# First version of a fused three-layer gated GNN, layer norm, graph attention and layer norm kernel, written in raw engine blocks with a software pipeline over the batch

A Trainium2 kernel in raw Bass, reviewed for correctness before it was run.

## The reference

~~~python
import numpy as np
import jax
import jax.numpy as jnp
def _softmax(x, axis=-1):
    return jax.nn.softmax(x, axis=axis)
def _gelu(x):
    return jax.nn.gelu(x, approximate=True)
def _silu(x):
    return jax.nn.silu(x)
def _sigmoid(x):
    return jax.nn.sigmoid(x)
def _layernorm(x, axis=-1, eps=1e-05):
    m = jnp.mean(x, axis=axis, keepdims=True)
    v = jnp.var(x, axis=axis, keepdims=True)
    return (x - m) / jnp.sqrt(v + eps)
def _scatter_add(tgt, idx, src, axis=0):
    return tgt.at[idx].add(src)
def _segment_sum(src, seg, n):
    return jax.ops.segment_sum(src, seg, n)
kernel_name = 'mk_adj_resnorm_d2_adj_r2_d4aa5c'
def setup_inputs(seed: int=0):
    np.random.seed(seed)
    _w = jnp.asarray
    def _rec_inputs():
        import jax
        import jax.numpy as jnp
        _gk = jax.random.key(seed)
        x = -0.0002928 + 1 * jax.random.normal(jax.random.fold_in(_gk, 1), (16, 512, 128), jnp.float32)
        _a = jax.random.bernoulli(jax.random.fold_in(_gk, 2), 0.015625, (16, 512, 512))
        adj = _a.astype(jnp.int32)
        return (x, adj)
    x, adj = _rec_inputs()
    def _L0_gnn_setup():
        import jax, jax.numpy as jnp
        import numpy as np
        OUT = 128
        NUM_LAYERS = 3
        def _gru_cell(inp, h, w_ih, w_hh, b_ih, b_hh):
            gi = inp @ w_ih.T + b_ih
            gh = h @ w_hh.T + b_hh
            i_r, i_z, i_n = jnp.split(gi, 3, axis=-1)
            h_r, h_z, h_n = jnp.split(gh, 3, axis=-1)
            r = jax.nn.sigmoid(i_r + h_r)
            z = jax.nn.sigmoid(i_z + h_z)
            n = jnp.tanh(i_n + r * h_n)
            return (1.0 - z) * n + z * h
        key = jax.random.key(seed)
        ks = jax.random.split(key, 8)
        B, N, D = (32, 256, 128)
        x = jax.random.normal(ks[0], (B, N, D), dtype=jnp.float32)
        adj = jax.random.randint(ks[1], (B, N, N), 0, 2, dtype=jnp.int32)
        s = 1.0 / np.sqrt(OUT)
        weight = jax.random.uniform(ks[2], (NUM_LAYERS, OUT, OUT), jnp.float32, -s, s)
        w_ih = jax.random.uniform(ks[3], (3 * OUT, OUT), jnp.float32, -s, s)
        w_hh = jax.random.uniform(ks[4], (3 * OUT, OUT), jnp.float32, -s, s)
        b_ih = jax.random.uniform(ks[5], (3 * OUT,), jnp.float32, -s, s)
        b_hh = jax.random.uniform(ks[6], (3 * OUT,), jnp.float32, -s, s)
        return {'x': x, 'adj': adj, 'weight': weight, 'w_ih': w_ih, 'w_hh': w_hh, 'b_ih': b_ih, 'b_hh': b_hh}
    _L0_gnn_all = _L0_gnn_setup()
    _L0_gnn_in = {k: v for k, v in _L0_gnn_all.items() if k in ('weight', 'w_ih', 'w_hh', 'b_ih', 'b_hh')}
    del _L0_gnn_all
    def _L1_gnn_setup():
        import jax, jax.numpy as jnp
        import numpy as np
        B, N, F_IN, F_OUT = (8, 1024, 128, 128)
        ALPHA = 0.2
        NEG_BIG = -9000000000000000.0
        key = jax.random.key(seed)
        k1, k2, k3, k4 = jax.random.split(key, 4)
        x = jax.random.normal(k1, (B, N, F_IN), dtype=jnp.float32)
        adj = jax.random.randint(k2, (B, N, N), 0, 2, dtype=jnp.int32)
        gain = 1.414
        lim_W = gain * np.sqrt(6.0 / (F_IN + F_OUT))
        W = jax.random.uniform(k3, (F_IN, F_OUT), dtype=jnp.float32, minval=-lim_W, maxval=lim_W)
        lim_a = gain * np.sqrt(6.0 / (2 * F_OUT + 1))
        a = jax.random.uniform(k4, (2 * F_OUT, 1), dtype=jnp.float32, minval=-lim_a, maxval=lim_a)
        return {'x': x, 'adj': adj, 'W': W, 'a': a}
    _L1_gnn_all = _L1_gnn_setup()
    _L1_gnn_in = {k: v for k, v in _L1_gnn_all.items() if k in ('W', 'a')}
    del _L1_gnn_all
    return {'x': x, 'adj': adj, 'L0_gnn_weight': _L0_gnn_in['weight'], 'L0_gnn_w_ih': _L0_gnn_in['w_ih'], 'L0_gnn_w_hh': _L0_gnn_in['w_hh'], 'L0_gnn_b_ih': _L0_gnn_in['b_ih'], 'L0_gnn_b_hh': _L0_gnn_in['b_hh'], 'L1_gnn_W': _L1_gnn_in['W'], 'L1_gnn_a': _L1_gnn_in['a']}
def reference(x, adj, L0_gnn_weight, L0_gnn_w_ih, L0_gnn_w_hh, L0_gnn_b_ih, L0_gnn_b_hh, L1_gnn_W, L1_gnn_a):
    import jax
    import jax.numpy as jnp
    def _L0_gnn_ref(x, adj, weight, w_ih, w_hh, b_ih, b_hh):
        import jax, jax.numpy as jnp
        import numpy as np
        OUT = 128
        NUM_LAYERS = 3
        def _gru_cell(inp, h, w_ih, w_hh, b_ih, b_hh):
            gi = inp @ w_ih.T + b_ih
            gh = h @ w_hh.T + b_hh
            i_r, i_z, i_n = jnp.split(gi, 3, axis=-1)
            h_r, h_z, h_n = jnp.split(gh, 3, axis=-1)
            r = jax.nn.sigmoid(i_r + h_r)
            z = jax.nn.sigmoid(i_z + h_z)
            n = jnp.tanh(i_n + r * h_n)
            return (1.0 - z) * n + z * h
        A = (adj != 0).astype(x.dtype)
        h = x
        L = weight.shape[0]
        for i in range(L):
            m = jnp.einsum('bnd,de->bne', h, weight[i])
            aggr = jnp.einsum('bst,bsd->btd', A, m)
            h = _gru_cell(aggr, h, w_ih, w_hh, b_ih, b_hh)
        return h
    def _L1_gnn_ref(x, adj, W, a):
        import jax, jax.numpy as jnp
        import numpy as np
        B, N, F_IN, F_OUT = (8, 1024, 128, 128)
        ALPHA = 0.2
        NEG_BIG = -9000000000000000.0
        h = jnp.einsum('bnf,fo->bno', x, W)
        a1 = a[:F_OUT, 0]
        a2 = a[F_OUT:, 0]
        s1 = h @ a1
        s2 = h @ a2
        e = jax.nn.leaky_relu(s1[:, :, None] + s2[:, None, :], negative_slope=ALPHA)
        att = jnp.where(adj > 0, e, jnp.float32(NEG_BIG))
        att = jax.nn.softmax(att, axis=1)
        h_prime = jnp.einsum('bij,bjo->bio', att, h)
        return jax.nn.elu(h_prime)
    x = _layernorm(x + _L0_gnn_ref(x, adj, L0_gnn_weight, L0_gnn_w_ih, L0_gnn_w_hh, L0_gnn_b_ih, L0_gnn_b_hh), axis=-1)
    x = _layernorm(x + _L1_gnn_ref(x, adj, L1_gnn_W, L1_gnn_a), axis=-1)
    return x
_drawn_inputs = setup_inputs
def setup_inputs(seed=0):
    import zlib
    import numpy as np
    out = dict(_drawn_inputs(seed))
    spreads = {}
    factors = {}
    for name, (base, spread) in spreads.items():
        noise = np.random.default_rng([zlib.crc32(name.encode()), seed]).standard_normal(out[name].shape)
        drawn = base * np.exp(spread * noise) if base else spread * noise
        out[name] = jnp.asarray(drawn.astype(out[name].dtype))
    for name, factor in factors.items():
        out[name] = (out[name] * factor).astype(out[name].dtype)
    return out
~~~

## The kernel

A first version; none has passed the check yet.

The kernel keeps several batch elements in flight: iteration t runs layer 2 of batch t-2, layer 1 of batch t-1, layer 0 of batch t, and the attention block of batch t-3. Each layer's weight is folded with `w_ih` beforehand, activations stay transposed, and matmuls use a high and a low float32r part to keep near-fp32 accuracy at the faster rate. Sigmoids become tanh of half the argument. The softmax mask is added in PSUM by a matmul of the non-edges with a diagonal of -2^53. Inside the trips, hand-overs between engines are counted by semaphores, with values computed from the loop index.

~~~python
from contextlib import ExitStack
import concourse.bass as bass
from concourse import mybir
def gnn_gat_kernel(nc, x, adj, weight, w_ih, w_hh, b_ih, b_hh, gat_w, gat_a, out):
    f32, f32r, bf16, i32 = mybir.dt.float32, mybir.dt.float32r, mybir.dt.bfloat16, mybir.dt.int32
    ALU, ACT = mybir.AluOpType, mybir.ActivationFunctionType
    B, N, D = x.shape
    P = 128
    NT = N // P
    LAYERS = weight.shape[0]
    GATES = 3
    RING = 5
    LAG = LAYERS
    BIG = float(2 ** 53)
    ALPHA = 0.2
    EPS = 1e-5
    def is_int(t):
        return not isinstance(t, bass.RuntimeValue)
    def has_layer(t, k):
        return not is_int(t) or 0 <= t - k < B
    def has_gat(t):
        return not is_int(t) or 0 <= t - LAG < B
    def has_nat(t, k):
        return not is_int(t) or 1 <= t <= B
    def slot(t, k):
        q = LAYERS * t - LAYERS + (LAYERS - 1 - k)
        if is_int(t):
            q += (1 if t == 0 else 0) - (1 if t == B + 1 else 0)
        return q
    def turn(t, k):
        return 2 * t - 2 + k
    def split_count(t, k):
        return 2 * t + (1 - k)
    x_t = x.rearrange("b (s p) d -> b p s d", p=P)
    adj_t = adj.rearrange("b (s p) n -> b p s n", p=P)
    out_t = out.rearrange("b (s p) d -> b p s d", p=P)
    ctx = ExitStack()
    with ctx:
        def sb(name, shape, dt=f32):
            return ctx.enter_context(nc.sbuf_tensor(name, shape, dt))
        def sem(name):
            return ctx.enter_context(nc.semaphore(name))
        ident = sb("ident", [P, P])
        ident_r = sb("ident_r", [P, P], f32r)
        mask_eye = sb("mask_eye", [P, P], bf16)
        w_nat = sb("w_nat", [P, LAYERS, D])
        wih_nat = sb("wih_nat", [P, GATES, D])
        whh_nat = sb("whh_nat", [P, GATES, D])
        rows = sb("rows", [8, P])
        cols = sb("cols", [P, 8])
        w_T = sb("w_T", [P, LAYERS, D])
        wih_T = sb("wih_T", [P, GATES * D])
        gatw = sb("gatw", [P, D])
        gatw_T = sb("gatw_T", [P, D])
        a_wide = sb("a_wide", [P, 2, P])
        whh_hi = sb("whh_hi", [P, GATES * D], f32r)
        whh_lo = sb("whh_lo", [P, GATES * D], f32r)
        wc_hi = sb("wc_hi", [P, LAYERS, GATES * D], f32r)
        wc_lo = sb("wc_lo", [P, LAYERS, GATES * D], f32r)
        wa1_hi = sb("wa1_hi", [P, P], f32r)
        wa1_lo = sb("wa1_lo", [P, P], f32r)
        wa2x4 = sb("wa2x4", [P, D])
        half_b = sb("half_b", [P, GATES])
        tick = sb("tick", [P, 8])
        eps = sb("eps", [P, NT])
        minus_half = sb("minus_half", [P, NT])
        x_nat = sb("x_nat", [P, NT, D])
        x_res = sb("x_res", [P, NT, D])
        adj_in = sb("adj_in", [P, NT, N], i32)
        edge = sb("edge", [P, RING, NT, N], f32r)
        off = sb("off", [P, RING, NT, N], bf16)
        hT = sb("hT", [P, LAYERS + 1, N])
        hT_hi = sb("hT_hi", [P, LAYERS, N], f32r)
        hT_lo = sb("hT_lo", [P, LAYERS, N], f32r)
        h_nat = sb("h_nat", [P, LAYERS, 2, NT * D], f32r)
        agg_hi = sb("agg_hi", [P, N], f32r)
        agg_lo = sb("agg_lo", [P, N], f32r)
        hn = sb("hn", [P, N])
        tr = sb("tr", [P, N])
        tz = sb("tz", [P, N])
        t1 = sb("t1", [P, N])
        t2 = sb("t2", [P, N])
        nn = sb("nn", [P, N])
        dd = sb("dd", [P, N])
        ee = sb("ee", [P, N])
        y1 = sb("y1", [P, NT, D])
        y2 = sb("y2", [P, NT, D])
        stats = sb("stats", [P, 2, NT, 6])
        mv = sb("mv", [P, 2, NT, 2])
        var_eps = sb("var_eps", [P, 2, NT])
        rstd = sb("rstd", [P, 2, NT])
        x1 = sb("x1", [P, NT, D])
        x1T_hi = sb("x1T_hi", [P, N], f32r)
        x1T_lo = sb("x1T_lo", [P, N], f32r)
        s2_junk = sb("s2_junk", [P, NT, D])
        s2x4 = sb("s2x4", [P, NT])
        relu4 = sb("relu4", [P, 2, N])
        neg_e = sb("neg_e", [P, 2, N])
        neg_max = sb("neg_max", [P, NT])
        prob = sb("prob", [P, NT, N])
        col_sum = sb("col_sum", [P, NT])
        inv_sum = sb("inv_sum", [P, NT])
        x1_div = sb("x1_div", [P, NT, D])
        yT = sb("yT", [P, N])
        elu_q = sb("elu_q", [P, NT * D])
        elu_e = sb("elu_e", [P, NT * D])
        res = sb("res", [P, NT * D])
        out_nat = sb("out_nat", [P, NT, D])
        def bank(name, n=512, dt=f32):
            return ctx.enter_context(nc.psum_tensor(name, [P, n], dt))
        p_agg = bank("p_agg")
        p_hn = bank("p_hn")
        p_r = bank("p_r")
        p_z = bank("p_z")
        p_in = bank("p_in")
        p_turn = bank("p_turn", 2 * N, f32r)
        p_gat = bank("p_gat")
        p_xT = p_turn[:, 0:N].bitcast(f32)
        p_odd = p_turn[:, N:2 * N].bitcast(f32)
        p_score = [p_gat[:, :], p_odd]
        const_in = sem("const_in")
        made_ident = sem("made_ident")
        made_const = sem("made_const")
        const_turned = sem("const_turned")
        const_kept = sem("const_kept")
        const_mul = sem("const_mul")
        const_hi = sem("const_hi")
        const_lo = sem("const_lo")
        x_in = sem("x_in")
        x_res_in = sem("x_res_in")
        adj_loaded = sem("adj_loaded")
        edge_made = sem("edge_made")
        off_made = sem("off_made")
        x_hi_made = sem("x_hi_made")
        x_lo_made = sem("x_lo_made")
        xT_turned = sem("xT_turned")
        xT_kept = sem("xT_kept")
        xT_hi_made = sem("xT_hi_made")
        xT_lo_made = sem("xT_lo_made")
        agg_done = sem("agg_done")
        agg_hi_made = sem("agg_hi_made")
        agg_lo_made = sem("agg_lo_made")
        hn_done = sem("hn_done")
        hn_kept = sem("hn_kept")
        r_done = sem("r_done")
        in_done = sem("in_done")
        z_done = sem("z_done")
        r_tanh = sem("r_tanh")
        z_tanh = sem("z_tanh")
        t1_made = sem("t1_made")
        t2_made = sem("t2_made")
        n_tanh = sem("n_tanh")
        d_made = sem("d_made")
        e_made = sem("e_made")
        h_made = sem("h_made")
        h_hi_made = sem("h_hi_made")
        h_lo_made = sem("h_lo_made")
        nat_turned = sem("nat_turned")
        nat_kept = sem("nat_kept")
        h3_turned = sem("h3_turned")
        y1_made = sem("y1_made")
        y2_made = sem("y2_made")
        stats_made = sem("stats_made")
        var1_made = sem("var1_made")
        var2_made = sem("var2_made")
        eps_added = sem("eps_added")
        rstd1_made = sem("rstd1_made")
        rstd2_made = sem("rstd2_made")
        x1_made = sem("x1_made")
        x1T_turned = sem("x1T_turned")
        x1T_hi_made = sem("x1T_hi_made")
        x1T_lo_made = sem("x1T_lo_made")
        s2_made = sem("s2_made")
        score_done = sem("score_done")
        relu_done = sem("relu_done")
        nege_made = sem("nege_made")
        exp_done = sem("exp_done")
        inv_made = sem("inv_made")
        div_made = sem("div_made")
        att_done = sem("att_done")
        yT_kept = sem("yT_kept")
        gat_done = sem("gat_done")
        q_made = sem("q_made")
        elu_exp = sem("elu_exp")
        res_made = sem("res_made")
        out_made = sem("out_made")
        stored = sem("stored")
        block = ctx.enter_context(nc.Block())
        def run(eng, iteration):
            for t in range(LAG):
                iteration(t)
            with eng.Fori(LAG, B) as t:
                iteration(t)
            for t in range(B, B + LAG):
                iteration(t)
        @block.sync
        def _(sp):
            def load_adj(b):
                sp.dma_start(adj_in[:, :, :], adj_t[b]).then_inc(adj_loaded, 16)
            sp.dma_start(x_nat[:, :, :], x_t[0]).then_inc(x_in, 16)
            load_adj(0)
            loads = [(w_nat[:, :, :], weight.rearrange("l d e -> d l e")),
                     (wih_nat[:, :, :], w_ih.rearrange("(g p) e -> p g e", p=P)),
                     (whh_nat[:, :, :], w_hh.rearrange("(g p) e -> p g e", p=P)),
                     (rows[0:3, :], b_ih.rearrange("(g p) -> g p", p=P)),
                     (rows[3:6, :], b_hh.rearrange("(g p) -> g p", p=P)),
                     (rows[6:8, :], gat_a.rearrange("(g p) o -> g (p o)", p=P)),
                     (gatw[:, :], gat_w)]
            for dst, src in loads:
                sp.dma_start(dst, src).then_inc(const_in, 16)
            def store(b):
                sp.wait_ge(out_made, b + 1)
                sp.dma_start(out_t[b], out_nat[:, :, :]).then_inc(stored, 16)
            def iteration(t):
                if has_layer(t + 1, 0):
                    sp.wait_ge(xT_turned, t + 1)
                    sp.wait_ge(x_lo_made, t + 1)
                    sp.dma_start(x_nat[:, :, :], x_t[t + 1]).then_inc(x_in, 16)
                    sp.wait_ge(edge_made, t + 1)
                    sp.wait_ge(off_made, t + 1)
                    load_adj(t + 1)
                if has_gat(t + 1):
                    if not is_int(t) or t - LAG >= 0:
                        sp.wait_ge(y1_made, t - LAG + 1)
                    sp.dma_start(x_res[:, :, :], x_t[t + 1 - LAG]).then_inc(x_res_in, 16)
                if not is_int(t) or t - LAG >= 1:
                    store(t - LAG - 1)
            for t in range(LAG + 1):
                iteration(t)
            with sp.Fori(LAG + 1, B - 1) as t:
                iteration(t)
            for t in range(B - 1, B + LAG):
                iteration(t)
            store(B - 1)
            sp.wait_ge(stored, 16 * B)
        @block.gpsimd
        def _(pool):
            nc.gpsimd.memset(ident[:, :], 0.0).then_inc(made_ident, 1)
            nc.gpsimd.memset(mask_eye[:, :], 0.0).then_inc(made_ident, 1)
            pool.wait_ge(made_ident, 2)
            for m, v in ((ident, 1.0), (mask_eye, -BIG)):
                nc.gpsimd.affine_select(out=m[:, :], in_=m[:, :], compare_op=ALU.not_equal, fill=v, base=0,
                                        pattern=[[-1, P]], channel_multiplier=1).then_inc(made_ident, 1)
            nc.gpsimd.memset(minus_half[:, :], -0.5).then_inc(made_ident, 1)
            nc.gpsimd.memset(eps[:, :], EPS).then_inc(made_ident, 1)
            pool.wait_ge(made_ident, 6)
            def root(which, count):
                nc.gpsimd.tensor_tensor(var_eps[:, which, :], mv[:, which, :, 1], eps[:, :], ALU.add)\
                    .then_inc(eps_added, 1)
                pool.wait_ge(eps_added, count)
                return nc.gpsimd.tensor_tensor(rstd[:, which, :], var_eps[:, which, :], minus_half[:, :], ALU.pow)
            def iteration(t):
                b = t - LAG
                pool.wait_ge(var1_made, b + 1)
                root(0, 2 * b + 1).then_inc(rstd1_made, 1)
                pool.wait_ge(var2_made, b + 1)
                root(1, 2 * b + 2).then_inc(rstd2_made, 1)
            with pool.Fori(LAG, B + LAG) as t:
                iteration(t)
        @block.tensor
        def _(pe):
            def split_product(dst, w_hi, w_lo, r_hi, r_lo, start, stop):
                nc.tensor.matmul(dst, w_lo, r_hi, start=start, stop=False)
                nc.tensor.matmul(dst, w_hi, r_lo, start=False, stop=False)
                return nc.tensor.matmul(dst, w_hi, r_hi, start=False, stop=stop)
            pe.wait_ge(made_ident, 5)
            pe.wait_ge(const_in, 16 * 7)
            for k in range(LAYERS):
                nc.tensor.transpose(p_agg[:, k * P:(k + 1) * P], w_nat[:, k, :], ident[:, :])
            nc.tensor.transpose(p_agg[:, 3 * P:4 * P], gatw[:, :], ident[:, :]).then_inc(const_turned, 1)
            for g in range(GATES):
                nc.tensor.transpose(p_hn[:, g * P:(g + 1) * P], wih_nat[:, g, :], ident[:, :])
            nc.tensor.transpose(p_hn[:, 3 * P:3 * P + 8], rows[:, :], ident[0:8, 0:8]).then_inc(const_turned, 1)
            for g in range(GATES):
                last = nc.tensor.transpose(p_r[:, g * P:(g + 1) * P], whh_nat[:, g, :], ident[:, :])
            last.then_inc(const_turned, 1)
            pe.wait_ge(const_kept, 6)
            for k, dst in enumerate((p_z, p_in, p_gat)):
                nc.tensor.matmul(dst[:, 0:GATES * D], w_T[:, k, :], wih_T[:, :], start=True, stop=True)\
                    .then_inc(const_mul, 1)
            nc.tensor.matmul(p_xT[:, 0:P], gatw_T[:, :], a_wide[:, 0, :], start=True, stop=True)\
                .then_inc(const_mul, 1)
            nc.tensor.matmul(p_odd[:, 0:D], a_wide[:, 1, :], gatw_T[:, :], start=True, stop=True)\
                .then_inc(const_mul, 1)
            pe.wait_ge(const_hi, 6)
            pe.wait_ge(const_lo, 5)
            def layer(t, k):
                q, b = slot(t, k), t - k
                first = is_int(t) and q == 0
                if k == 0:
                    pe.wait_ge(x_hi_made, b + 1)
                    pe.wait_ge(x_lo_made, b + 1)
                    pe.wait_ge(edge_made, b + 1)
                else:
                    pe.wait_ge(nat_kept, turn(t if k == 1 else t - 1, k - 1) + 1)
                if not first:
                    pe.wait_ge(agg_lo_made, q)
                for s in range(NT):
                    for part in (1, 0):
                        last = nc.tensor.matmul(p_agg[:, :], h_nat[:, k, part, s * D:(s + 1) * D],
                                                edge[:, b % RING, s, :],
                                                start=(s == 0 and part == 1), stop=(s == NT - 1 and part == 0))
                last.then_inc(agg_done, 1)
                if k == 0:
                    pe.wait_ge(xT_hi_made, b + 1)
                    pe.wait_ge(xT_lo_made, b + 1)
                h = (hT_hi[:, k, :], hT_lo[:, k, :])
                def w(hi, lo, g):
                    return hi[:, g * D:(g + 1) * D], lo[:, g * D:(g + 1) * D]
                if not first:
                    pe.wait_ge(hn_kept, q)
                split_product(p_hn[:, :], *w(whh_hi, whh_lo, 2), *h, True, True).then_inc(hn_done, 1)
                if not first:
                    pe.wait_ge(r_tanh, q)
                split_product(p_r[:, :], *w(whh_hi, whh_lo, 0), *h, True, False)
                if not first:
                    pe.wait_ge(z_tanh, q)
                split_product(p_z[:, :], *w(whh_hi, whh_lo, 1), *h, True, False)
                pe.wait_ge(agg_hi_made, q + 1)
                pe.wait_ge(agg_lo_made, q + 1)
                a = (agg_hi[:, :], agg_lo[:, :])
                wc = (wc_hi[:, k, :], wc_lo[:, k, :])
                split_product(p_r[:, :], *w(*wc, 0), *a, False, True).then_inc(r_done, 1)
                if not first:
                    pe.wait_ge(t2_made, q)
                if k == LAYERS - 1 and (not is_int(t) or has_gat(t - 1)):
                    pe.wait_ge(res_made, t - 1 - LAG + 1)
                split_product(p_in[:, :], *w(*wc, 2), *a, True, True).then_inc(in_done, 1)
                split_product(p_z[:, :], *w(*wc, 1), *a, False, True).then_inc(z_done, 1)
            def to_nat(t, k):
                src = t - 1 if k == 0 else t
                pe.wait_ge(h_hi_made, split_count(src, k))
                pe.wait_ge(h_lo_made, split_count(src, k))
                if k == 0:
                    if not is_int(t) or t >= 2:
                        pe.wait_ge(nat_kept, turn(t - 1, 1) + 1)
                    else:
                        pe.wait_ge(xT_lo_made, t)
                else:
                    if has_layer(t, 0):
                        pe.wait_ge(xT_lo_made, t + 1)
                    pe.wait_ge(nat_kept, turn(t, 0) + 1)
                    if has_gat(t):
                        pe.wait_ge(nege_made, NT * (t - LAG) + NT)
                for part, src_T in ((0, hT_hi), (1, hT_lo)):
                    for s in range(NT):
                        last = nc.tensor.transpose(p_turn[:, part * N + s * P:part * N + (s + 1) * P],
                                                   src_T[:, k + 1, s * P:(s + 1) * P], ident_r[:, :])
                last.then_inc(nat_turned, 1)
            def iteration(t):
                b = t - LAG
                if has_gat(t):
                    pe.wait_ge(h_made, slot(t - 1, 2) + 1)
                    if not is_int(t) or b > 0:
                        pe.wait_ge(yT_kept, b)
                    for s in range(NT):
                        last = nc.tensor.transpose(p_gat[:, s * P:(s + 1) * P], hT[:, LAYERS, s * P:(s + 1) * P],
                                                   ident[:, :])
                    last.then_inc(h3_turned, 1)
                if has_layer(t, 2):
                    layer(t, 2)
                if has_nat(t, 0):
                    to_nat(t, 0)
                if has_gat(t):
                    pe.wait_ge(x1_made, b + 1)
                    for s in range(NT):
                        last = nc.tensor.transpose(p_gat[:, s * P:(s + 1) * P], x1[:, s, :], ident[:, :])
                    last.then_inc(x1T_turned, 1)
                if has_layer(t, 1):
                    layer(t, 1)
                if has_layer(t, 0):
                    pe.wait_ge(x_in, 16 * (t + 1))
                    if has_nat(t, 0):
                        pe.wait_ge(nat_kept, turn(t, 0) + 1)
                    for s in range(NT):
                        last = nc.tensor.transpose(p_xT[:, s * P:(s + 1) * P], x_nat[:, s, :], ident[:, :])
                    last.then_inc(xT_turned, 1)
                if has_gat(t):
                    pe.wait_ge(x1T_hi_made, b + 1)
                    pe.wait_ge(x1T_lo_made, b + 1)
                    pe.wait_ge(nat_kept, turn(t, 0) + 1) if has_nat(t, 0) else None
                    for j in range(NT):
                        if j >= 2:
                            pe.wait_ge(nege_made, NT * b + j - 1)
                        dst = p_score[j % 2]
                        split_product(dst, wa1_hi[:, :], wa1_lo[:, :], x1T_hi[:, :], x1T_lo[:, :], True, False)
                        for s in range(NT):
                            last = nc.tensor.matmul(dst[:, s * P:(s + 1) * P],
                                                    off[:, b % RING, s, j * P:(j + 1) * P], mask_eye[:, :],
                                                    start=False, stop=(s == NT - 1))
                        last.then_inc(score_done, 1)
                if has_layer(t, 0):
                    layer(t, 0)
                if has_nat(t, 1):
                    to_nat(t, 1)
                if has_gat(t):
                    pe.wait_ge(div_made, b + 1)
                    pe.wait_ge(exp_done, NT * b + NT)
                    pe.wait_ge(nege_made, NT * b + NT)
                    for j in range(NT):
                        last = nc.tensor.matmul(p_gat[:, :], x1_div[:, j, :], prob[:, j, :],
                                                start=(j == 0), stop=(j == NT - 1))
                    last.then_inc(att_done, 1)
                    pe.wait_ge(yT_kept, b + 1)
                    if has_layer(t, 0):
                        pe.wait_ge(t2_made, slot(t, 0) + 1)
                    for s in range(NT):
                        last = nc.tensor.matmul(p_in[:, s * D:(s + 1) * D], yT[:, s * P:(s + 1) * P], gatw[:, :],
                                                start=True, stop=True)
                    last.then_inc(gat_done, 1)
            run(pe, iteration)
        @block.scalar
        def _(act):
            act.wait_ge(const_turned, 1)
            nc.scalar.activation(w_T[:, :, :], p_agg[:, 0:3 * P].rearrange("p (l d) -> p l d", l=LAYERS),
                                 ACT.Identity).then_inc(const_kept, 1)
            nc.scalar.activation(gatw_T[:, :], p_agg[:, 3 * P:4 * P], ACT.Identity).then_inc(const_kept, 1)
            act.wait_ge(const_turned, 2)
            nc.scalar.activation(wih_T[:, :], p_hn[:, 0:GATES * D], ACT.Identity).then_inc(const_kept, 1)
            nc.scalar.activation(cols[:, :], p_hn[:, 3 * P:3 * P + 8], ACT.Identity).then_inc(const_kept, 1)
            act.wait_ge(const_turned, 3)
            nc.scalar.activation(whh_hi[:, :], p_r[:, 0:GATES * D], ACT.Identity).then_inc(const_hi, 1)
            for k, src in enumerate((p_z, p_in, p_gat)):
                act.wait_ge(const_mul, k + 1)
                nc.scalar.activation(wc_hi[:, k, :], src[:, 0:GATES * D], ACT.Identity).then_inc(const_hi, 1)
            act.wait_ge(const_mul, 4)
            nc.scalar.activation(wa1_hi[:, :], p_xT[:, 0:P], ACT.Identity).then_inc(const_hi, 1)
            act.wait_ge(const_mul, 5)
            nc.scalar.activation(wa2x4[:, :], p_odd[:, 0:D], ACT.Identity, scale=4.0).then_inc(const_hi, 1)
            act.wait_ge(made_const, 3)
            act.wait_ge(const_kept, 6)
            def agg_part(t, k):
                act.wait_ge(agg_done, slot(t, k) + 1)
                nc.scalar.activation(agg_hi[:, :], p_agg[:, :], ACT.Identity).then_inc(agg_hi_made, 1)
            def gates(t, k):
                q = slot(t, k)
                later = not (is_int(t) and q == 0)
                act.wait_ge(hn_done, q + 1)
                if later:
                    act.wait_ge(t1_made, q)
                nc.scalar.activation(hn[:, :], p_hn[:, :], ACT.Identity, bias=half_b[:, 2:3], scale=0.5)\
                    .then_inc(hn_kept, 1)
                act.wait_ge(r_done, q + 1)
                nc.scalar.activation(tr[:, :], p_r[:, :], ACT.Tanh, bias=half_b[:, 0:1], scale=0.5)\
                    .then_inc(r_tanh, 1)
                act.wait_ge(z_done, q + 1)
                if later:
                    act.wait_ge(e_made, q)
                nc.scalar.activation(tz[:, :], p_z[:, :], ACT.Tanh, bias=half_b[:, 1:2], scale=0.5)\
                    .then_inc(z_tanh, 1)
                act.wait_ge(t2_made, q + 1)
                if later:
                    act.wait_ge(h_made, q)
                nc.scalar.activation(nn[:, :], t2[:, :], ACT.Tanh, bias=cols[:, 2:3]).then_inc(n_tanh, 1)
            def keep_nat(t, k):
                act.wait_ge(nat_turned, turn(t, k) + 1)
                nc.scalar.activation(h_nat[:, k + 1, :, :], p_turn[:, :].bitcast(f32).rearrange("p (h n) -> p h n", h=2), ACT.Identity)\
                    .then_inc(nat_kept, 1)
            def iteration(t):
                b = t - LAG
                if has_layer(t, 2):
                    agg_part(t, 2)
                    gates(t, 2)
                if has_nat(t, 0):
                    keep_nat(t, 0)
                if has_gat(t):
                    act.wait_ge(x1T_turned, b + 1)
                    nc.scalar.activation(x1T_hi[:, :], p_gat[:, :], ACT.Identity).then_inc(x1T_hi_made, 1)
                if has_layer(t, 1):
                    agg_part(t, 1)
                    gates(t, 1)
                if has_layer(t, 0):
                    act.wait_ge(xT_turned, t + 1)
                    if not is_int(t) or t >= 1:
                        act.wait_ge(d_made, slot(t - 1, 0) + 1)
                    nc.scalar.activation(hT[:, 0, :], p_xT, ACT.Identity).then_inc(xT_kept, 1)
                    nc.scalar.activation(hT_hi[:, 0, :], p_xT, ACT.Identity).then_inc(xT_hi_made, 1)
                if has_gat(t):
                    act.wait_ge(s2_made, b + 1)
                    for j in range(NT):
                        act.wait_ge(score_done, NT * b + j + 1)
                        if j >= 2:
                            act.wait_ge(nege_made, NT * b + j - 1)
                        nc.scalar.activation(relu4[:, j % 2, :], p_score[j % 2], ACT.Relu,
                                             bias=s2x4[:, j:j + 1], scale=4.0).then_inc(relu_done, 1)
                        if j >= 1:
                            exp_tile(b, j - 1)
                    exp_tile(b, NT - 1)
                if has_layer(t, 0):
                    agg_part(t, 0)
                    gates(t, 0)
                if has_nat(t, 1):
                    keep_nat(t, 1)
                if has_gat(t):
                    act.wait_ge(att_done, b + 1)
                    nc.scalar.activation(yT[:, :], p_gat[:, :], ACT.Identity).then_inc(yT_kept, 1)
                    elu(t)
            def exp_tile(b, j):
                act.wait_ge(nege_made, NT * b + j + 1)
                nc.scalar.activation(prob[:, j, :], neg_e[:, j % 2, :], ACT.Exp, bias=neg_max[:, j:j + 1],
                                     scale=-1.0, accum_out=col_sum[:, j:j + 1]).then_inc(exp_done, 1)
            def elu(t):
                b = t - LAG
                act.wait_ge(gat_done, b + 1)
                nc.scalar.activation(elu_q[:, :], p_in[:, :], ACT.Relu, scale=-1.0).then_inc(q_made, 1)
                act.wait_ge(q_made, b + 1)
                nc.scalar.activation(elu_e[:, :], elu_q[:, :], ACT.Exp, scale=-1.0).then_inc(elu_exp, 1)
            run(act, iteration)
        @block.vector
        def _(dve):
            dve.wait_ge(made_ident, 5)
            nc.vector.tensor_copy(ident_r[:, :], ident[:, :]).then_inc(made_const, 1)
            dve.wait_ge(const_kept, 4)
            for g in range(2):
                nc.vector.tensor_copy(a_wide[:, g, :], cols[:, 6 + g:7 + g].broadcast_to([P, P]))\
                    .then_inc(const_kept, 1)
            nc.vector.tensor_tensor(t1[:, 0:2], cols[:, 0:2], cols[:, 3:5], ALU.add).then_inc(made_const, 1)
            nc.vector.tensor_scalar(half_b[:, 2:3], cols[:, 5:6], 0.5, None, ALU.mult)
            dve.wait_ge(made_const, 2)
            nc.vector.tensor_scalar(half_b[:, 0:2], t1[:, 0:2], 0.5, None, ALU.mult).then_inc(made_const, 1)
            dve.wait_ge(const_hi, 1)
            nc.vector.tensor_tensor(whh_lo[:, :], p_r[:, 0:GATES * D], whh_hi[:, :].bitcast(f32), ALU.subtract)\
                .then_inc(const_lo, 1)
            for k, src in enumerate((p_z, p_in, p_gat)):
                dve.wait_ge(const_hi, k + 2)
                nc.vector.tensor_tensor(wc_lo[:, k, :], src[:, 0:GATES * D], wc_hi[:, k, :].bitcast(f32),
                                        ALU.subtract).then_inc(const_lo, 1)
            dve.wait_ge(const_hi, 5)
            nc.vector.tensor_tensor(wa1_lo[:, :], p_xT[:, 0:P], wa1_hi[:, :].bitcast(f32), ALU.subtract)\
                .then_inc(const_lo, 1)
            dve.wait_ge(const_hi, 6)
            def agg_part(t, k):
                q = slot(t, k)
                dve.wait_ge(agg_hi_made, q + 1)
                nc.vector.tensor_tensor(agg_lo[:, :], p_agg[:, :], agg_hi[:, :].bitcast(f32), ALU.subtract)\
                    .then_inc(agg_lo_made, 1)
            def n_gate(t, k):
                q = slot(t, k)
                dve.wait_ge(hn_kept, q + 1)
                dve.wait_ge(r_tanh, q + 1)
                nc.vector.scalar_tensor_tensor(t1[:, :], tr[:, :], 1.0, hn[:, :], ALU.add, ALU.mult)\
                    .then_inc(t1_made, 1)
                dve.wait_ge(t1_made, q + 1)
                dve.wait_ge(in_done, q + 1)
                if not (is_int(t) and q == 0):
                    dve.wait_ge(n_tanh, q)
                nc.vector.tensor_tensor(t2[:, :], p_in[:, :], t1[:, :], ALU.add).then_inc(t2_made, 1)
            def finish(t, k):
                q = slot(t, k)
                dve.wait_ge(n_tanh, q + 1)
                if k == 0:
                    dve.wait_ge(xT_kept, t + 1)
                nc.vector.tensor_tensor(dd[:, :], hT[:, k, :], nn[:, :], ALU.subtract).then_inc(d_made, 1)
                dve.wait_ge(d_made, q + 1)
                dve.wait_ge(z_tanh, q + 1)
                nc.vector.scalar_tensor_tensor(ee[:, :], tz[:, :], 1.0, dd[:, :], ALU.add, ALU.mult)\
                    .then_inc(e_made, 1)
                dve.wait_ge(e_made, q + 1)
                nc.vector.scalar_tensor_tensor(hT[:, k + 1, :], ee[:, :], 0.5, nn[:, :], ALU.mult, ALU.add)\
                    .then_inc(h_made, 1)
                if k < LAYERS - 1:
                    dve.wait_ge(h_made, q + 1)
                    nc.vector.tensor_copy(hT_hi[:, k + 1, :], hT[:, k + 1, :]).then_inc(h_hi_made, 1)
                    dve.wait_ge(h_hi_made, split_count(t, k))
                    nc.vector.tensor_tensor(hT_lo[:, k + 1, :], hT[:, k + 1, :], hT_hi[:, k + 1, :].bitcast(f32),
                                            ALU.subtract).then_inc(h_lo_made, 1)
            def after_wait(n):
                nc.vector.memset(tick[:, n:n + 1], 0.0)
            def moments(which, src, count, done):
                for s in range(NT):
                    last = nc.vector.bn_stats(stats[:, which, s, :], src[:, s, :])
                last.then_inc(stats_made, 1)
                dve.wait_ge(stats_made, count)
                after_wait(which)
                for s in range(NT):
                    last = nc.vector.bn_aggr(mv[:, which, s, :], stats[:, which, s, :])
                last.then_inc(done, 1)
            def normalize(which, dst, src):
                for s in range(NT):
                    last = nc.vector.tensor_scalar(dst[:, s, :], src[:, s, :], mv[:, which, s, 0:1],
                                                   rstd[:, which, s:s + 1], ALU.subtract, ALU.mult)
                return last
            def elu_res(t):
                b = t - LAG
                dve.wait_ge(q_made, b + 1)
                nc.vector.scalar_tensor_tensor(res[:, :], p_in[:, :], 0.0, x1[:, :, :].rearrange("p s d -> p (s d)"),
                                               ALU.max, ALU.add).then_inc(res_made, 1)
            def norm2(t):
                b = t - LAG
                dve.wait_ge(elu_exp, b + 1)
                dve.wait_ge(res_made, b + 1)
                nc.vector.scalar_tensor_tensor(y2[:, :, :].rearrange("p s d -> p (s d)"), elu_e[:, :], -1.0, res[:, :],
                                               ALU.add, ALU.add).then_inc(y2_made, 1)
                dve.wait_ge(y2_made, b + 1)
                moments(1, y2, 2 * b + 2, var2_made)
            def finish2(t):
                b = t - LAG
                dve.wait_ge(rstd2_made, b + 1)
                if not is_int(b) or b >= 1:
                    dve.wait_ge(stored, 16 * b)
                normalize(1, out_nat, y2).then_inc(out_made, 1)
            def iteration(t):
                b = t - LAG
                if has_layer(t, 0):
                    dve.wait_ge(adj_loaded, 16 * (t + 1))
                    nc.vector.tensor_scalar(edge[:, t % RING, :, :], adj_in[:, :, :], 0.0, None, ALU.not_equal)\
                        .then_inc(edge_made, 1)
                if has_gat(t):
                    dve.wait_ge(h3_turned, b + 1)
                    dve.wait_ge(x_res_in, 16 * (b + 1))
                    nc.vector.tensor_tensor(y1[:, :, :], p_gat[:, :].rearrange("p (s d) -> p s d", s=NT),
                                            x_res[:, :, :], ALU.add).then_inc(y1_made, 1)
                if has_layer(t, 2):
                    agg_part(t, 2)
                if has_gat(t):
                    dve.wait_ge(y1_made, b + 1)
                    moments(0, y1, 2 * b + 1, var1_made)
                if has_layer(t, 0):
                    nc.vector.tensor_scalar(off[:, t % RING, :, :], adj_in[:, :, :], 0.0, None, ALU.is_le)\
                        .then_inc(off_made, 1)
                if has_gat(t):
                    dve.wait_ge(rstd1_made, b + 1)
                    normalize(0, x1, y1).then_inc(x1_made, 1)
                if has_layer(t, 2):
                    n_gate(t, 2)
                if has_layer(t, 0):
                    dve.wait_ge(x_in, 16 * (t + 1))
                    if not is_int(t) or t >= 1:
                        dve.wait_ge(agg_done, slot(t - 1, 0) + 1)
                    nc.vector.tensor_copy(h_nat[:, 0, 0, :].rearrange("p (s d) -> p s d", s=NT),
                                          x_nat[:, :, :]).then_inc(x_hi_made, 1)
                    dve.wait_ge(x_hi_made, t + 1)
                    nc.vector.tensor_tensor(h_nat[:, 0, 1, :].rearrange("p (s d) -> p s d", s=NT),
                                            x_nat[:, :, :],
                                            h_nat[:, 0, 0, :].bitcast(f32).rearrange("p (s d) -> p s d", s=NT),
                                            ALU.subtract).then_inc(x_lo_made, 1)
                if has_gat(t):
                    dve.wait_ge(x1T_hi_made, b + 1)
                    nc.vector.tensor_tensor(x1T_lo[:, :], p_gat[:, :], x1T_hi[:, :].bitcast(f32), ALU.subtract)\
                        .then_inc(x1T_lo_made, 1)
                if has_layer(t, 2):
                    finish(t, 2)
                if has_layer(t, 1):
                    agg_part(t, 1)
                if has_gat(t):
                    dve.wait_ge(x1_made, b + 1)
                    for s in range(NT):
                        last = nc.vector.tensor_tensor_reduce(s2_junk[:, s, :], x1[:, s, :], wa2x4[:, :], 1.0, 0.0,
                                                              ALU.mult, ALU.add, s2x4[:, s:s + 1])
                    last.then_inc(s2_made, 1)
                if has_layer(t, 1):
                    n_gate(t, 1)
                if has_layer(t, 0):
                    dve.wait_ge(xT_hi_made, t + 1)
                    nc.vector.tensor_tensor(hT_lo[:, 0, :], p_xT, hT_hi[:, 0, :].bitcast(f32), ALU.subtract)\
                        .then_inc(xT_lo_made, 1)
                if has_layer(t, 1):
                    finish(t, 1)
                if has_gat(t):
                    for j in range(NT):
                        dve.wait_ge(relu_done, NT * b + j + 1)
                        if j >= 2:
                            dve.wait_ge(exp_done, NT * b + j - 1)
                        after_wait(2 + j)
                        nc.vector.tensor_tensor_reduce(neg_e[:, j % 2, :], p_score[j % 2], relu4[:, j % 2, :],
                                                       -ALPHA, 3e38, ALU.add, ALU.min, neg_max[:, j:j + 1])\
                            .then_inc(nege_made, 1)
                if has_layer(t, 0):
                    agg_part(t, 0)
                if has_gat(t):
                    dve.wait_ge(exp_done, NT * b + NT)
                    nc.vector.reciprocal(inv_sum[:, :], col_sum[:, :]).then_inc(inv_made, 1)
                    dve.wait_ge(inv_made, b + 1)
                    for s in range(NT):
                        last = nc.vector.tensor_scalar(x1_div[:, s, :], x1[:, s, :], inv_sum[:, s:s + 1], None,
                                                       ALU.mult)
                    last.then_inc(div_made, 1)
                if has_layer(t, 0):
                    n_gate(t, 0)
                    finish(t, 0)
                if has_gat(t):
                    elu_res(t)
                    norm2(t)
                    finish2(t)
            run(dve, iteration)
_INS = ["x", "adj", "L0_gnn_weight", "L0_gnn_w_ih", "L0_gnn_w_hh", "L0_gnn_b_ih", "L0_gnn_b_hh", "L1_gnn_W",
        "L1_gnn_a"]
def kernel(**inputs):
    import numpy as _np
    import concourse.bacc as _bacc
    from concourse import mybir as _mybir
    from concourse.bass_utils import run_bass_kernel_spmd as _run
    nc = _bacc.Bacc("TRN2", target_bir_lowering=False, num_devices=1)
    arrays, args = {}, []
    for name in _INS:
        a = _np.ascontiguousarray(inputs[name])
        arrays[f"in_{name}"] = a
        args.append(nc.dram_tensor(f"in_{name}", a.shape, _mybir.dt.from_np(a.dtype), kind="ExternalInput").ap())
    shape = arrays["in_x"].shape
    args.append(nc.dram_tensor("out_0", shape, _mybir.dt.float32, kind="ExternalOutput").ap())
    gnn_gat_kernel(nc, *args)
    r = _run(nc, [arrays], core_ids=[0])
    return r.results[0]["out_0"]
~~~

## The check

The check is the build for the chip, then a run in the instruction-level simulator with its race detector on. The run must end, and the outputs must be finite and agree with the reference within bounds. The ways it can end:

A. it passes
B. a data race: two accesses to the same memory (SBUF, PSUM or DRAM) that nothing orders, a PSUM bank conflict among them
C. a semaphore race: a wait that different increments can meet, or an increment or clear that is not ordered with a wait and can change what the wait sees
D. deadlock or hang: instructions wait on each other for ever, whether the build finds the cycle, the simulator stops, or the run times out
E. NaN or inf turns up in an output or on the way
F. wrong values: finite, but they differ from the reference by more than the check allows
G. a read of memory that was never written or still holds another tile's data, or an access out of bounds
H. the build refuses the kernel: no space, an operand or instruction that the hardware rules do not allow, or a check of the builder such as low-precision accumulation
I. the chip stops the program with an error

## The review, before the run

**Counters.** `slot` gives 0 at t=0, then 1,2 at t=1 and 3,4,5 at t=2. At the end it gives 45,46 at t=16 and 47 at t=17, so all 48 layers are numbered in the order PE, ACT and DVE run them. `turn` runs 0..31. `split_count` gives 1 for (0,0), 2 for (1,1), 31 for (15,0) and 32 for (16,1), matching the order of `finish`. Runtime trips of 3..15 need no edge corrections. Waits such as `res_made` and `stored` only fall to 0 at t=3, which is harmless.

**p_in.** This bank is shared by the gates and the attention output, so the last trips matter.
- Layer 2 waits for `res_made`, and DVE's `elu_res` first waits for `q_made`. Both readers of the previous attention output are therefore done.
- The `gat` matmuls wait for `t2_made` only if `has_layer(t, 0)`.
- At t=16, `to_nat(16,1)` has waited for `h_hi_made` 32, which follows t2 of layer 1.
- At t=17, `x1T_lo_made` follows `n_gate(17,2)` on DVE.
- At t=18, `x1_made` follows `elu_res(17)`. All three are closed.

**p_turn, p_odd, p_xT.**
- `to_nat(t,1)` waits for `xT_lo_made`, `nat_kept` and all four `nege_made`.
- `to_nat(1,0)` waits for `xT_lo_made` 1.
- Scores wait for `nat_kept`. At t=17 that wait is skipped, but `layer(17,2)` already waited for `nat_kept` 32.

**p_gat.** Its uses go h3, y1, x1T, hi/lo, scores 0 and 2, attention, yT. Each step is tied by `x1_made`, `x1T_lo_made`, `nege_made` or `yT_kept`. ACT and DVE reads of one bank are always serialised, for instance by `agg_hi_made`, `xT_hi_made` and `relu_done`. The PSUM page of the Trainium skill makes two simultaneous readers a collision, so this matters.

**SBUF reuse.**
- `edge` slot t%5 last held batch t-5, read at t-3. `off` was last read at t-2. DVE has waited past both.
- `hn`, `tr`, `tz`, `t2` and `nn` are guarded by `t1_made`, `e_made`, `n_tanh` and `h_made`.
- `hT[3]` is rewritten only after `h3_turned`.
- `x_nat`, `adj_in`, `x_res` and `out_nat` each have one DMA in flight, with all readers waited for.
- `relu4`, `neg_e`, `prob` and `col_sum` are closed through `nege_made`, `exp_done` and `att_done`.
- Same-engine read-after-write carries a semaphore wait, for example `stats_made`, `t1_made`, `inv_made` and `q_made`.

**Semaphore order.** `const_kept` mixes ACT (four) and DVE (two), but DVE increments only after seeing 4. `const_in` is waited for at the full 112.

**Deadlock.** Walking one steady trip through PE, ACT, DVE, Pool and SP finds every wait pointing to earlier work. The store of batch b-1 needs only trip t-1's output.

**Space.** SBUF comes to about 193,800 bytes per partition. PSUM is exactly eight banks, with `p_turn` taking two.

**Numerics.**
- The GRU algebra gives n + z(h-n).
- `neg_e` is -(leaky(e) - 0.2·s2), and the shift is constant along the softmax axis.
- A fully masked column rounds to -2^53 everywhere and gives uniform weights, like the reference.
- The exp argument never exceeds 0, so no infinity appears. Variance is biased in both.
- All attention buffers are written before they are read.

**Least trust.** The score step rests on interfaces more than on ordering. `tensor_tensor_reduce` must scale before taking the min. The mask matmuls accumulate on quarters of a bank, with `stop` only on the last. `b % RING` indexes a matmul operand from a runtime value. Pool `ALU.pow` and float32r transposes are similar build-side questions. Dtypes and shapes agree in each, and nothing shown forbids them.

Chances: A 0.64, B 0.08, C 0.03, D 0.02, E 0.03, F 0.06, G 0.02, H 0.11, I 0.01.

Forecast: A

## The result

The version passed the check.

## Why

The run ended, its outputs agreed with the reference, and the race detector reported nothing. No run with a part left out is shown. The orderings and counts below are therefore read from the code, and every slip named here was not run.

**Layer numbering.** All gate semaphores compare against `slot(t, k)`. Trip 0 gives 0, trip 1 gives 1 and 2, trip 2 gives 3, 4 and 5, trip 16 gives 45 and 46, and trip 17 gives 47. That makes 48 layers, and each gate semaphore rises by one per layer. The line `q += (1 if t == 0 else 0) - (1 if t == B + 1 else 0)` repairs the two ends. Without the minus term, trip 17 would use 48. ACT would then wait for `agg_done` 49, which never comes, and the kernel would hang.

**The second bank of `p_turn`.** `p_odd` holds scores 1 and 3, and `to_nat(t, 1)` later overwrites it. In a middle trip, `layer(t, 0)` already waits for `agg_lo_made`, which DVE issues after all four `nege_made`. At t=16 there is no layer 0, and `h_hi_made` 32 precedes the `nege_made` steps on DVE. There `pe.wait_ge(nege_made, NT * (t - LAG) + NT)` alone protects score 3. Leaving it out would let the transposes overwrite a bank still being read.

**`p_in`.** The gates and the attention output share this bank. In a middle trip it is ordered twice in each direction:
- The output matmuls wait for `yT_kept`, which ACT issues after `gates(t, 0)` has waited for `t2_made`. PE also waits for `t2_made` directly.
- The next layer 2 waits for `res_made`. It also waits for `agg_lo_made`, which DVE issues after `elu_res` of the trip before.

**Accumulation groups.** `p_r` and `p_z` are both open before the aggregated half arrives, but each has its own 2 KiB bank. The PSUM page of the Trainium skill says a group's first matmul clears the written-bits of its whole bank on the quadrants it writes. Each group here fills a bank. Were they narrower and packed into one bank, the second group's first matmul would make the first group overwrite its partial sum. In the score step the split product opens the full bank, and the mask matmuls use `start=False` on quarters, so they add.

**Score banks.** DVE waits for `relu_done` before reading a score that ACT has read. For tiles 2 and 3, PE refills that bank after `nege_made` of tile j-2, so the readers of one score and the writer of the next do not overlap.

**Rings.** `off[:, t % RING, :, :]` is written while batch t-3 still awaits its score matmuls in the same trip. With `RING = 5` the slots differ. With 3 they would coincide, and the mask would be the wrong batch's.

**Mask size.** With edge probability 1/64, a column of 512 has no edge with probability of about 3.1e-4, so some 2.6 of the 8192 columns are expected to be empty. The reference gives such a column uniform weights. At 2^53 the fp32 spacing is 2^30, so s1 is absorbed and every entry is equal. A `BIG` too small to absorb s1 would leave uneven weights there.

**What stays open.** The pass shows that `tensor_tensor_reduce` scales before its minimum in the simulator, and that Pool `ALU.pow` and float32r transposes build. It does not show the margin to the tolerance, nor which of the many overlapping waits are needed.

## On a chip

Two engines on one bank and quadrant at the same time raise an error on the chip, so the serialised reads above must also hold under real timing. The ScalarE page of the Trainium skill measures `exp` off by up to 165 ULP, and nothing shown says whether the simulator reproduces that, nor how the float32r products and Pool `pow` round on hardware. No chip run is shown.

## The review in hindsight

The forecast was right. What decided it was numbering both ends of the pipeline rather than only the middle: "At the end it gives 45,46 at t=16 and 47 at t=17, so all 48 layers are numbered in the order PE, ACT and DVE run them", followed by walking `p_in` through t=16, 17 and 18. The middle trips carry overlapping waits, so a missing one could be hidden there and show at an end.

The review was also right to close `p_turn` through "all four `nege_made`". It did not single out t=16 as the trip where that wait stands alone.

There is a real gap. The banks `p_agg`, `p_hn`, `p_r` and `p_z` get no entry of their own, and the two groups held open together in `p_r` and `p_z` are not mentioned. The lines `p_r = bank("p_r")` and `p_z = bank("p_z")` would have closed the question of the two groups at once. The reuse of the four banks rests on PE's waits for `agg_lo_made`, `hn_kept`, `r_tanh` and `z_tanh`.

The doubts about `tensor_tensor_reduce`, Pool `pow` and float32r transposes could not be settled from the code shown. Giving them a share under H and F instead of a verdict was fair.

## What to carry to other kernels

In a software pipeline with counted semaphores, write out the count for every trip at both ends, where a stage is missing and an off-by-one count can mean a hang or a wait that is met too early. For each shared PSUM bank, check the trips in which a stage drops out, because a wait that is redundant in the middle can be the only one there. Give accumulation groups that stay open together separate banks, and check that a ring has more slots than the distance in trips from a write to its last read, and that each write is ordered after the last read of the batch it replaces.
